# A change to a kernel

A Trainium2 kernel in Tile for eight cores. Each change is traced through the code before it is run; then its result is given, and at the end why.

## The inputs

From the reference program:

~~~python
kernel_name = 'mk_perceiver_d1_seqx_r4_5c6122'
~~~

The reference program's inputs, by name, type and shape, before any split over the cores:

~~~text
x: bfloat16 [8, 64, 256]
ctx_1024: bfloat16 [8, 1601, 256]
L0_xattn_Wq: bfloat16 [256, 256]
L0_xattn_bq: bfloat16 [256]
L0_xattn_Wk: bfloat16 [256, 256]
L0_xattn_bk: bfloat16 [256]
L0_xattn_Wv: bfloat16 [256, 256]
L0_xattn_bv: bfloat16 [256]
L0_xattn_Wo: bfloat16 [256, 256]
L0_xattn_bo: bfloat16 [256]
L0_attn_key: bfloat16 [4, 512, 256]
L0_attn_value: bfloat16 [4, 512, 256]
L0_attn_in_proj_weight: bfloat16 [768, 256]
L0_attn_out_proj_weight: bfloat16 [256, 256]
L0_ffn_Wg: bfloat16 [256, 8]
L0_ffn_bg: bfloat16 [8]
L0_ffn_W1: bfloat16 [8, 256, 1024]
L0_ffn_b1: bfloat16 [8, 1024]
L0_ffn_W2: bfloat16 [8, 1024, 256]
L0_ffn_b2: bfloat16 [8, 256]
~~~

## The kernel

This version passes the check below.

~~~python
from concourse import mybir
import concourse.bass as bass
BF = mybir.dt.bfloat16
F32 = mybir.dt.float32
ACT = mybir.ActivationFunctionType
ALU = mybir.AluOpType
AX = mybir.AxisListType
NCH = 13
GROUPS = ([0], [1, 2, 3], [4, 5, 6, 7], [8, 9, 10, 11], [12])
VGROUPS = ([0, 1], [2, 3], [4, 5], [6, 7], [8, 9], [10, 11], [12])
def input_shard_spec():
    b = (("core_a", "core_b", "hbm"), None, None)
    return {"x": b, "ctx_1024": b}
def kernel(tc, ins, outs):
    nc = tc.nc
    out = outs[0]
    with (
        tc.sbuf_pool(name="const", bufs=1) as cp,
        tc.sbuf_pool(name="big", bufs=1) as bp,
        tc.sbuf_pool(name="work", bufs=3) as wp,
        tc.psum_pool(name="ps_s", bufs=4) as ps_s,
        tc.psum_pool(name="ps_a", bufs=1) as ps_a,
        tc.psum_pool(name="ps_m", bufs=3) as ps_m,
    ):
        body(tc, nc, ins, out, cp, bp, wp, ps_s, ps_a, ps_m)
def kp_of(ch):
    return 128 if ch < 12 else 65
def body(tc, nc, ins, out, cp, bp, wp, ps_s, ps_a, ps_m):
    V, S, P, T, D = nc.vector, nc.scalar, nc.gpsimd, nc.tensor, nc.sync
    order = tc.manual_schedule(engines={T.engine, V.engine, S.engine, P.engine})
    order.__enter__()
    wz = cp.tile([128, 128], BF, name="wz")
    V.memset(wz[:], 0.0)
    bq = cp.tile([128, 256], BF, name="bq")
    V.memset(bq[:], 0.0)
    ident = cp.tile([128, 128], BF, name="ident")
    V.memset(ident[:], 0.0)
    ones = cp.tile([128, 128], BF, name="ones")
    V.memset(ones[:], 1.0)
    bmask = cp.tile([128, 8, 64], BF, name="bmask")
    V.memset(bmask[:], 0.25)
    eps = cp.tile([128, 1], F32, name="eps")
    V.memset(eps[:], 1e-5)
    va, va_t = {}, {}
    for sub in VGROUPS:
        t = bp.tile([128, 2, 16, 17], BF, name=f"va{sub[0]}")
        V.memset(t[:, :, :, 16:17], 1.0)
        va_t[sub[0]] = t
        for i, ch in enumerate(sub):
            va[ch] = t[:, i]
    b2 = cp.tile([128, 256], BF, name="b2")
    V.memset(b2[:], 0.0)
    b1 = cp.tile([128, 8, 128], BF, name="b1")
    V.memset(b1[:], 0.0)
    def load_t(name, ap):
        t = bp.tile([128, 2, ap.shape[0]], BF, name=name)
        D.dma_start_transpose(out=t[:], in_=ap)
        return t
    x_sb = bp.tile([64, 256], BF, name="x_sb")
    D.dma_start(out=x_sb[:], in_=ins["x"][0])
    wk = bp.tile([128, 2, 256], BF, name="wk")
    S.dma_start(out=wk[:], in_=ins["L0_xattn_Wk"].rearrange("(c p) i -> p c i", p=128))
    wq = bp.tile([128, 2, 256], BF, name="wq")
    P.dma_start(out=wq[:], in_=ins["L0_xattn_Wq"].rearrange("(c p) i -> p c i", p=128))
    P.dma_start(out=bq[0:1], in_=ins["L0_xattn_bq"].rearrange("(o d) -> o d", o=1))
    bk = cp.tile([128, 2], BF, name="bk")
    with nc.allow_non_contiguous_dma(reason="256 bias values"):
        P.dma_start(out=bk[:], in_=ins["L0_xattn_bk"].rearrange("(c p) -> p c", p=128))
    bv = cp.tile([128, 256], BF, name="bv")
    P.dma_start(out=bv[:], in_=ins["L0_xattn_bv"].rearrange("(o d) -> o d", o=1).to_broadcast([128, 256]))
    S.preload_act_table_set("natural_log_exp_and_others")
    cin = ins["ctx_1024"][0]
    ctxT = {}
    lateT = {}
    ctxT[0] = load_t("ctxT0", cin[0:512])
    wvT = load_t("wvT", ins["L0_xattn_Wv"][:, :])
    ctxT[4] = load_t("ctxT4", cin[512:1024])
    ctxT[8] = bp.tile([128, 2, 592], BF, name="ctxT8")
    D.dma_start_transpose(out=ctxT[8][:, :, 0:576], in_=cin[1024:1600])
    with nc.allow_non_contiguous_dma(reason="the last key, transposed"):
        D.dma_start(out=ctxT[8][:, :, 576:577], in_=cin[1600:1601].rearrange("o (k p) -> p k o", p=128))
    w1, w2 = [], []
    def load_expert(e):
        a = bp.tile([128, 2, 1024], BF, name=f"w1_{e}")
        D.dma_start(out=a[:], in_=ins["L0_ffn_W1"][e].rearrange("(k p) h -> p k h", p=128))
        w1.append(a)
        a = bp.tile([128, 8, 256], BF, name=f"w2_{e}")
        D.dma_start(out=a[:], in_=ins["L0_ffn_W2"][e].rearrange("(j p) d -> p j d", p=128))
        w2.append(a)
    lateT["woT"] = load_t("woT", ins["L0_xattn_Wo"][:, :])
    load_expert(0)
    wiT = load_t("wiT", ins["L0_attn_in_proj_weight"][:, :])
    for i, n in enumerate(("wiqT", "wikT", "wivT")):
        lateT[n] = wiT[:, :, i * 256:(i + 1) * 256]
    load_expert(1)
    lateT["wo2T"] = load_t("wo2T", ins["L0_attn_out_proj_weight"][:, :])
    xbo = bp.tile([128, 256], BF, name="xbo")
    D.dma_start(out=xbo[0:64], in_=ins["x"][0])
    D.dma_start(out=xbo[64:128], in_=ins["L0_xattn_bo"].rearrange("(o d) -> o d", o=1).to_broadcast([64, 256]))
    wg = cp.tile([128, 2, 8], BF, name="wg")
    D.dma_start(out=wg[:], in_=ins["L0_ffn_Wg"].rearrange("(c p) e -> p c e", p=128))
    bg = cp.tile([128, 8], BF, name="bg")
    V.memset(bg[:], 0.0)
    D.dma_start(out=bg[0:1], in_=ins["L0_ffn_bg"].rearrange("(o d) -> o d", o=1))
    D.dma_start(out=b1[0:8], in_=ins["L0_ffn_b1"].rearrange("e (j p) -> j e p", p=128))
    D.dma_start(out=b2[0:8], in_=ins["L0_ffn_b2"][:, :])
    for e in range(2, 8):
        load_expert(e)
    P.affine_select(out=ident[:], in_=ident[:], compare_op=ALU.not_equal, fill=1.0, base=0,
                    pattern=[[-1, 128]], channel_multiplier=1)
    P.affine_select(out=bmask[:], in_=bmask[:], compare_op=ALU.is_ge, fill=0.0, base=0,
                    pattern=[[-16, 8], [0, 64]], channel_multiplier=1)
    P.affine_select(out=bmask[:], in_=bmask[:], compare_op=ALU.is_ge, fill=0.0, base=15,
                    pattern=[[16, 8], [0, 64]], channel_multiplier=-1)
    state = {"first": True, "safe": False}
    chk = cp.tile([128, 2, 16], F32, name="chk")
    def bank(dtype=F32, cols=512):
        return ps_m.tile([128, cols], dtype, tag="m", name="mbank")
    def copy(eng, o, i):
        if eng is S:
            S.activation(o, i, ACT.Copy)
        else:
            eng.tensor_copy(o, i)
    def transpose_w(src, name, eng):
        dst = bp.tile([128, 2, 256], BF, name=name)
        ps = bank(BF, 512)
        pv = ps[:].rearrange("p (k c o) -> p k c o", k=2, c=2)
        for k in range(2):
            for c in range(2):
                T.transpose(pv[:, k, c], src[:, c, k * 128:(k + 1) * 128], ident[:])
        copy(eng, dst[:].rearrange("p k o -> p (k o)"), ps[:])
        return dst
    def warm(n, dst=None):
        if state["safe"]:
            return
        if dst is None:
            ps = bank(F32, 128)
            for _ in range(n):
                T.matmul(ps[:], wz[:], wz[:], start=True, stop=True)
        else:
            for _ in range(n):
                T.matmul(dst[:, 0:128], wz[:], wz[:], start=False, stop=False, skip_group_check=True)
    def stats(xin):
        st = wp.tile([64, 6], F32, tag="st", name="st")
        V.bn_stats(st[:], xin)
        mv = wp.tile([64, 2], F32, tag="mv", name="mv")
        V.bn_aggr(mv[:], st[:])
        lv = wp.tile([64, 1], F32, tag="lv", name="lv")
        S.activation(lv[:], mv[:, 1:2], ACT.Ln, bias=eps[0:64])
        rs = wp.tile([64, 1], F32, tag="rs", name="rs")
        S.activation(rs[:], lv[:], ACT.Exp, scale=-0.5)
        xc = wp.tile([64, 256], BF, tag="xc", name="xc")
        V.tensor_scalar(xc[:], xin, mv[:, 0:1], None, op0=ALU.subtract)
        dg = wp.tile([64, 64], BF, tag="dg", name="dg")
        V.tensor_scalar(dg[:], ident[0:64, 0:64], rs[:], None, op0=ALU.mult)
        return xc, dg
    def xpose(xc_dg, name, dup=False):
        xc, dg = xc_dg
        ps = bank(F32, 128)
        pv = ps[:].rearrange("p (k t) -> p k t", k=2)
        for k in range(2):
            T.matmul(pv[:, k], xc[:, k * 128:(k + 1) * 128], dg[:], start=True, stop=True)
        xT = bp.tile([128, 2, 64], BF, name=name)
        V.tensor_copy(xT[:], pv)
        if not dup:
            return xT
        xd = bp.tile([128, 2, 2, 64], BF, name=name + "d")
        S.activation(xd[:], pv.unsqueeze(2).to_broadcast([128, 2, 2, 64]), ACT.Copy)
        return xT, xd
    def normalise(a, which):
        rm = wp.tile([128, 16], F32, tag="rm", name="rm")
        V.reciprocal(chk[:, which], a[:, :, 16])
        V.tensor_tensor(rm[:], chk[:, which], par[:].rearrange("p g a -> p (g a)"), op=ALU.mult)
        os = []
        for c in range(2):
            o = wp.tile([128, 8, 16], BF, tag=f"o{c}", name="o")
            V.tensor_tensor(o[:], a[:, 8 * c:8 * c + 8, 0:16], rm[:, 8 * c:8 * c + 8].unsqueeze(2).to_broadcast([128, 8, 16]), op=ALU.mult)
            os.append(o)
        return os
    def project(os, wT, X, first, dst=None):
        oT = []
        for c in range(2):
            ps = bank(F32, 64)
            T.matmul(ps[:], os[c][:].rearrange("p h d -> p (h d)"), i2[:, 0:64], start=True, stop=True)
            t = wp.tile([128, 64], BF, tag=f"oT{c}", name="oT")
            copy((S, V)[c], t[:], ps[:])
            oT.append(t)
        if first:
            T.matmul(X[:, 256:512], i2[:], xbo[:], start=True, stop=False, skip_group_check=True)
        else:
            warm(2, dst)
        for c in range(2):
            T.matmul(X[0:64, 256:512], oT[c][:], wT[:, c], start=False, stop=False, skip_group_check=True)
    KT = {}
    off = {ch: i * 128 for chs in GROUPS for i, ch in enumerate(chs)}
    def keysT(ch, k, n):
        g = min(ch // 4 * 4, 8)
        return ctxT[g][:, k, (ch - g) * 128:(ch - g) * 128 + n]
    acc = ps_a.tile([128, 16, 17], F32, tag="acc", name="acc")
    def next_s():
        return ps_s.tile([128, 512], F32, tag="s", name="s")
    bkf = cp.tile([128, 2], F32, name="bkf")
    def g_keys(chs, c, eng, ps=None):
        n = sum(kp_of(c) for c in chs)
        ps = bank() if ps is None else ps
        for k in range(2):
            T.matmul(ps[:, 0:n], wkT[:, k, c * 128:(c + 1) * 128], keysT(chs[0], k, n), start=(k == 0), stop=(k == 1))
        t = bp.tile([128, n], BF, name=f"KT{chs[0]}_{c}")
        if eng is S:
            S.activation(t[:], ps[:, 0:n], ACT.Identity, bias=bkf[:, c:c + 1])
        else:
            V.tensor_tensor(t[:], ps[:, 0:n], bk[:, c:c + 1].to_broadcast([128, n]), op=ALU.add)
        for ch in chs:
            KT[ch, c] = t
    def g_values(sub):
        kp = kp_of(sub[0])
        m = len(sub)
        ps = bank()
        pv = ps[:].rearrange("p (j h d) -> p j h d", j=2, d=16)
        for j, ch in enumerate(sub):
            for k in range(2):
                T.matmul(ps[0:kp, j * 256:(j + 1) * 256], keysT(ch, k, kp), wvT[:, k], start=(k == 0), stop=(k == 1))
        dst = va_t[sub[0]][0:kp, 0:m, :, 0:16]
        V.tensor_tensor(dst, pv[0:kp, 0:m],
                        bv[0:kp].rearrange("p (h d) -> p h d", d=16).unsqueeze(1).to_broadcast([kp, m, 16, 16]), op=ALU.add)
    def score(ch, c, dm=None):
        kp = kp_of(ch)
        ps = next_s()
        T.matmul(ps[0:kp], KT[ch, c][:, off[ch]:off[ch] + kp], qblk[c][:].rearrange("p h q -> p (h q)"), start=True, stop=(dm is None))
        if dm is not None:
            T.matmul(ps[0:kp], ones[:, 0:kp], dm[:].rearrange("p g q -> p (g q)"), start=False, stop=True)
        pt = wp.tile([128, 512], BF, tag="pt", bufs=6, name="pt")
        S.activation(pt[0:kp], ps[0:kp], ACT.Exp)
        return pt
    def pv_acc(acc, ch, c, pt):
        kp = kp_of(ch)
        for pp in range(4):
            g = c * 4 + pp
            T.matmul(acc[:, 2 * g:2 * g + 2].rearrange("p h d -> p (h d)"), pt[0:kp, pp * 128:(pp + 1) * 128],
                     va[ch][0:kp, 2 * g:2 * g + 2].rearrange("p h d -> p (h d)"),
                     start=state["first"], stop=(ch == 12), skip_group_check=True)
            state["first"] = False
    G = GROUPS
    warm(22)
    xn1 = stats(x_sb[:])
    wkT = transpose_w(wk, "wkT", V)
    wqT = transpose_w(wq, "wqT", S)
    S.activation(bkf[:], bk[:], ACT.Copy)
    xn1T = xpose(xn1, "xn1T")
    psq = bank(F32, 128)
    pqv = psq[:].rearrange("p (c t) -> p c t", c=2)
    for c in range(2):
        T.matmul(pqv[:, c], bq[:, c * 128:(c + 1) * 128], ones[:, 0:64], start=(c == 0), stop=False, skip_group_check=True)
    g_keys(G[0], 0, S, next_s())
    g_keys(G[0], 1, V, next_s())
    for c in range(2):
        for k in range(2):
            T.matmul(pqv[:, c], wqT[:, k, c * 128:(c + 1) * 128], xn1T[:, k], start=False, stop=(k == 1), skip_group_check=True)
    qT = bp.tile([128, 2, 64], BF, name="qT")
    copy(S, qT[:], pqv)
    g_keys(G[1], 0, S, next_s())
    qblk = []
    for c in range(2):
        qb = bp.tile([128, 8, 64], BF, name=f"qblk{c}")
        V.tensor_tensor(qb[:], qT[:, c].unsqueeze(1).to_broadcast([128, 8, 64]), bmask[:], op=ALU.mult)
        qblk.append(qb)
    g_values([0, 1])
    g_keys(G[1], 1, V, next_s())
    pmask = cp.tile([128, 2, 64], BF, name="pmask")
    P.tensor_tensor(pmask[:], bmask[:, 0:2], bmask[:, 2:4], op=ALU.add)
    P.tensor_tensor(pmask[:], pmask[:], bmask[:, 4:6], op=ALU.add)
    P.tensor_tensor(pmask[:], pmask[:], bmask[:, 6:8], op=ALU.add)
    par = cp.tile([128, 8, 2], F32, name="par")
    P.memset(par[:], 0.0)
    P.memset(par[0:64, :, 0:1], 1.0)
    P.memset(par[64:128, :, 1:2], 1.0)
    i2 = cp.tile([128, 128], BF, name="i2")
    P.memset(i2[:, 64:128], 0.0)
    P.tensor_tensor(i2[:, 0:64], ident[:, 0:64], ident[:, 64:128], op=ALU.add)
    cmask = cp.tile([64, 2, 64], BF, name="cmask")
    P.memset(cmask[:], 0.0)
    P.affine_select(out=cmask[:], in_=cmask[:], compare_op=ALU.is_ge, fill=-1e30, base=0,
                    pattern=[[0, 2], [1, 64]], channel_multiplier=-1)
    blk8 = cp.tile([128, 8, 64], BF, name="blk8")
    P.memset(blk8[:], 0.0)
    P.affine_select(out=blk8[:], in_=blk8[:], compare_op=ALU.not_equal, fill=1.0, base=0,
                    pattern=[[-1, 8], [0, 64]], channel_multiplier=1)
    sel8 = cp.tile([128, 8, 128], BF, name="sel8")
    P.memset(sel8[:], 0.0)
    P.affine_select(out=sel8[:], in_=sel8[:], compare_op=ALU.not_equal, fill=1.0, base=0,
                    pattern=[[-1, 8], [0, 128]], channel_multiplier=1)
    gt = cp.tile([128, 128], BF, name="gt")
    P.memset(gt[:], 0.0)
    v2 = bp.tile([128, 2, 8, 17], BF, name="v2")
    P.memset(v2[:], 0.0)
    P.memset(v2[0:64, 0, :, 16:17], 1.0)
    P.memset(v2[64:128, 1, :, 16:17], 1.0)
    def K(g, c):
        return lambda: g_keys(G[g], c, V)
    def Vp(*sub):
        return lambda: g_values(list(sub))
    fill = {
        0: [None, Vp(2, 3)],
        1: [None, K(2, 0), None, K(2, 1), None, Vp(4, 5)],
        2: [None, None, None, Vp(6, 7), None, K(3, 0), None, K(3, 1)],
        3: [Vp(8, 9), None, None, None, Vp(10, 11), K(4, 0), K(4, 1), None],
        4: [Vp(12), None],
    }
    pend = []
    for gi, chs in enumerate(GROUPS):
        steps = [(ch, c) for ch in chs for c in range(2)]
        for i, (ch, c) in enumerate(steps):
            pend.append((ch, c, score(ch, c)))
            f = fill[gi][i]
            if f:
                f()
            if len(pend) > 3:
                pv_acc(acc, *pend.pop(0))
    for p in pend:
        pv_acc(acc, *p)
    o1 = normalise(acc, 0)
    def masks():
        s2 = [next_s() for _ in range(4)]
        for c in range(2):
            for g in range(4):
                T.matmul(s2[g][64 * c:64 * c + 64, 0:128], ident[0:64, 0:64], cmask[:].rearrange("p h k -> p (h k)"),
                         start=True, stop=False, skip_group_check=True)
        return s2
    s2 = masks()
    warm(11, s2[3][:, 256:384])
    X = ps_a.tile([128, 512], F32, tag="acc", name="X")
    project(o1, lateT["woT"], X, True)
    mine = bp.tile([64, 256], BF, name="mine")
    def rest(X, s2):
        warm(21, s2[3][:, 256:384])
        xn2T, xn2d = xpose(stats(X[0:64, 256:512]), "xn2T", True)
        warm(6, s2[3][:, 256:384])
        psq = bank(F32, 128)
        pq = psq[:].rearrange("p (c t) -> p c t", c=2)
        psk = bank(F32, 128)
        pk = psk[:].rearrange("p (c t) -> p c t", c=2)
        for w, o in (("wiqT", pq), ("wikT", pk)):
            for c in range(2):
                for k in range(2):
                    T.matmul(o[:, c], lateT[w][:, k, c * 128:(c + 1) * 128], xn2T[:, k], start=(k == 0), stop=(k == 1))
        psv = bank(F32, 256)
        for k in range(2):
            T.matmul(psv[:], xn2d[:, k].rearrange("p i t -> p (i t)"), lateT["wivT"][:, k], start=(k == 0), stop=(k == 1))
        warm(3, s2[3][:, 256:384])
        qb2 = wp.tile([128, 2, 2, 64], BF, name="qb2")
        V.tensor_tensor(qb2[:], pq.unsqueeze(2).to_broadcast([128, 2, 2, 64]), pmask[:].unsqueeze(1).to_broadcast([128, 2, 2, 64]), op=ALU.mult)
        kT2 = wp.tile([128, 2, 64], BF, name="kT2")
        S.activation(kT2[:], pk, ACT.Copy)
        if state["safe"]:
            nm = wp.tile([128, 8], F32, name="nm")
            for c in range(2):
                for g in range(4):
                    ps = bank(F32, 64)
                    T.matmul(ps[:], cmask[:].rearrange("p h q -> p (h q)"), ident[0:64, 0:64], start=True, stop=False)
                    T.matmul(ps[:], qb2[32 * g:32 * g + 32, c].rearrange("p a q -> p (a q)"), kT2[32 * g:32 * g + 32, c],
                             start=False, stop=True)
                    i = 4 * c + g
                    V.tensor_reduce(nm[:, i:i + 1], ps[:], axis=AX.X, op=ALU.max, negate=True)
                    dm = wp.tile([128, 128], BF, tag="dm2", name="dm2")
                    V.tensor_scalar(dm[:], ident[:], nm[:, i:i + 1], None, op0=ALU.mult)
                    T.matmul(s2[g][64 * c:64 * c + 64, 0:128], ones[:, 0:64], dm[:], start=False, stop=False, skip_group_check=True)
        for g in range(4):
            for c in range(2):
                T.matmul(s2[g][64 * c:64 * c + 64, 0:128], kT2[32 * g:32 * g + 32, c],
                         qb2[32 * g:32 * g + 32, c].rearrange("p a q -> p (a q)"), start=False, stop=True, skip_group_check=True)
        warm(6)
        pvv = psv[:].rearrange("p (c h d) -> p c h d", c=2, d=16)
        V.tensor_copy(v2[0:64, 0, :, 0:16], pvv[0:64, 0])
        V.tensor_copy(v2[64:128, 1, :, 0:16], pvv[64:128, 1])
        acc2 = bank(F32, 272)[:].rearrange("p (h d) -> p h d", d=17)
        for g in range(4):
            p2 = wp.tile([128, 128], BF, tag="p2", bufs=4, name="p2")
            S.activation(p2[:], s2[g][:, 0:128], ACT.Exp)
            for c in range(2):
                h = 8 * c + 2 * g
                T.matmul(acc2[:, h:h + 2].rearrange("p h d -> p (h d)"), p2[:],
                         v2[:, c, 2 * g:2 * g + 2].rearrange("p h d -> p (h d)"), start=True, stop=True)
        o2 = normalise(acc2, 1)
        if not state["safe"]:
            good = wp.tile([128, 2, 2, 16], BF, name="good")
            P.tensor_scalar(good[:, 0], chk[:], 2.0 ** 60, None, op0=ALU.is_le)
            P.tensor_scalar(good[:, 1], chk[:], 2.0 ** -60, None, op0=ALU.is_ge)
            flag = cp.tile([1, 1], mybir.dt.int32, name="flag")
        hbanks = {}
        def bias(e, ps):
            hbanks[e] = ps
            T.matmul(ps[:], b1[:, e], blk8[:].rearrange("p j t -> p (j t)"), start=True, stop=False, skip_group_check=True)
        bias(0, next_s())
        bias(1, next_s())
        if not state["safe"]:
            psf = bank(F32, 64)
            T.matmul(psf[:], ones[:], good[:].rearrange("p a b h -> p (a b h)"), start=True, stop=True)
            mn = wp.tile([1, 1], F32, name="mn")
            V.tensor_reduce(mn[:], psf[0:1], axis=AX.X, op=ALU.min)
            V.tensor_scalar(flag[:], mn[:], 127.5, None, op0=ALU.is_lt)
        warm(2, hbanks[1])
        project(o2, lateT["wo2T"], X, False, hbanks[1])
        bias(2, next_s())
        bias(3, next_s())
        bias(4, bank())
        bias(5, bank())
        warm(6, hbanks[5])
        st3 = stats(X[0:64, 256:512])
        xn3T = xpose(st3, "xn3T")
        def up(e):
            if e not in hbanks:
                bias(e, next_s())
            ps = hbanks[e]
            for j in range(8):
                for k in range(2):
                    T.matmul(ps[:, j * 64:(j + 1) * 64], w1[e][:, k, j * 128:(j + 1) * 128], xn3T[:, k],
                             start=False, stop=(k == 1), skip_group_check=True)
        def down(e):
            h = wp.tile([128, 8, 64], BF, tag="h", name="h")
            S.activation(h[:].rearrange("p j t -> p (j t)"), hbanks[e][:], ACT.Gelu)
            hg = wp.tile([128, 8, 64], BF, tag="hg", name="hg")
            V.tensor_tensor(hg[:], h[:], gb[:, e].unsqueeze(1).to_broadcast([128, 8, 64]), op=ALU.mult)
            for c in range(2):
                for j in range(8):
                    T.matmul(yps[c], w2[e][:, j, c * 128:(c + 1) * 128], hg[:, j],
                             start=False, stop=(e == 7 and j == 7), skip_group_check=True)
        warm(5, hbanks[5])
        psl = bank(F32, 8)
        T.matmul(psl[0:64], ones[:, 0:64], bg[:], start=True, stop=False)
        for k in range(2):
            T.matmul(psl[0:64], xn3T[:, k], wg[:, k], start=False, stop=(k == 1))
        up(0)
        up(1)
        m8 = wp.tile([64, 8], F32, name="m8")
        V.max(m8[:], psl[0:64])
        nm1 = wp.tile([64, 1], F32, name="nm1")
        V.tensor_scalar(nm1[:], m8[:, 0:1], -1.0, None, op0=ALU.mult)
        ex = wp.tile([64, 8], F32, name="ex")
        sm = wp.tile([64, 1], F32, name="sm")
        S.activation(ex[:], psl[0:64], ACT.Exp, bias=nm1[:], accum_out=sm[:])
        sel = wp.tile([64, 8], F32, name="sel")
        V.tensor_scalar(sel[:], psl[0:64], m8[:, 1:2], None, op0=ALU.is_ge)
        V.reciprocal(sm[:], sm[:])
        V.scalar_tensor_tensor(gt[0:64, 0:8], ex[:], sm[:], sel[:], op0=ALU.mult, op1=ALU.mult)
        up(2)
        psgt = bank(F32, 64)
        T.matmul(psgt[:], gt[:], ident[:, 0:64], start=True, stop=True)
        gT = wp.tile([128, 64], BF, name="gT")
        V.tensor_copy(gT[:], psgt[:])
        up(3)
        psg = bank(F32, 512)
        for e in range(8):
            T.matmul(psg[:, e * 64:(e + 1) * 64], sel8[:, e], gT[:], start=True, stop=True)
        gb = wp.tile([128, 8, 64], BF, name="gb")
        psgv = psg[:].rearrange("p (e t) -> p e t", e=8)
        V.tensor_copy(gb[:, 0:2], psgv[:, 0:2])
        yps = [X[:, 0:64], X[:, 64:128]]
        for c in range(2):
            T.matmul(yps[c], b2[:, c * 128:(c + 1) * 128], gT[:], start=False, stop=False, skip_group_check=True)
        up(4)
        up(5)
        down(0)
        V.tensor_copy(gb[:, 2:8], psgv[:, 2:8])
        for e in range(1, 8):
            down(e)
            if e + 5 < 8:
                up(e + 5)
        yT = wp.tile([128, 2, 64], BF, name="yT")
        V.tensor_copy(yT[:].rearrange("p c t -> p (c t)"), X[:, 0:128])
        for c in range(2):
            T.matmul(X[0:64, 256 + c * 128:384 + c * 128], yT[:, c], ident[:], start=False, stop=(c == 1), skip_group_check=True)
        if not state["safe"]:
            state["unsafe"] = nc.values_load(flag[:], min_val=0, max_val=1)
        V.tensor_copy(mine[:], X[0:64, 256:512])
    rest(X, s2)
    order.__exit__(None, None, None)
    def cross_safe():
        dms = []
        for c in range(2):
            mx = wp.tile([128, 4, len(GROUPS)], F32, tag="mx", name="mx")
            for gi, chs in enumerate(GROUPS):
                n = sum(kp_of(ch) for ch in chs)
                for pp in range(4):
                    ps = bank()
                    T.matmul(ps[:, 0:n], qblk[c][:, 2 * pp:2 * pp + 2].rearrange("p h q -> p (h q)"), KT[chs[0], c][:], start=True, stop=True)
                    V.tensor_reduce(mx[:, pp, gi:gi + 1], ps[:, 0:n], axis=AX.X, op=ALU.max)
            nm = wp.tile([128, 4], F32, tag="nmx", name="nmx")
            V.tensor_reduce(nm[:], mx[:], axis=AX.X, op=ALU.max, negate=True)
            dm = bp.tile([128, 4, 128], BF, name=f"dm{c}")
            for pp in range(4):
                V.tensor_scalar(dm[:, pp], ident[:], nm[:, pp:pp + 1], None, op0=ALU.mult)
            dms.append(dm)
        acc = ps_a.tile([128, 16, 17], F32, tag="acc", name="acc3")
        state["first"] = True
        for ch in range(NCH):
            for c in range(2):
                pv_acc(acc, ch, c, score(ch, c, dms[c]))
        os = normalise(acc, 0)
        X = ps_a.tile([128, 512], F32, tag="acc", name="Xs")
        project(os, lateT["woT"], X, True)
        return X
    state["safe"] = True
    with tc.If(state["unsafe"], preferred_fallthrough_block=False):
        rest(cross_safe(), masks())
    every = bp.tile([64, 8, 256], BF, name="every")
    with tc.collective(replica_groups=[list(range(8))], shared_outs=[every[:]], sems=1) as cc:
        (recv,) = cc.sems
        cc.remote_dma_broadcast_einops(every[:], mine[:], remote_sem=recv, repeat="R p f -> S p R f")
        cc.wait_inc(recv, 16, acquire=[every[:]])
    D.dma_start(out=out.rearrange("r p f -> p r f"), in_=every[:])
~~~

## The check

Each version is built for the chip and then run in the instruction-level simulator with its race detector on. The run must end, and the outputs must be finite and agree with the reference within bounds. A version can fail by a data race, a semaphore race, a deadlock, NaN or inf, wrong values, a read of memory that it has not written, or a refusal by the build. The simulator fills memory that was never written with NaN and refuses most reads of bytes that still belong to an earlier tile. Tile gives a tile its slot at its first write; tiles of one tag take their slots in the order in which the code first writes them, while other ready work may be reordered; a deadlock over slots is found when the kernel is built.

## Change 1, to the kernel above

~~~diff
--- before.py
+++ after.py
@@ -31,8 +31,8 @@
     order.__enter__()
     wz = cp.tile([128, 128], BF, name="wz")
     V.memset(wz[:], 0.0)
-    bq = cp.tile([128, 256], BF, name="bq")
-    V.memset(bq[:], 0.0)
+    bqk = cp.tile([128, 2, 256], BF, name="bqk")
+    V.memset(bqk[:], 0.0)
     ident = cp.tile([128, 128], BF, name="ident")
     V.memset(ident[:], 0.0)
     ones = cp.tile([128, 128], BF, name="ones")
@@ -62,10 +62,8 @@
     S.dma_start(out=wk[:], in_=ins["L0_xattn_Wk"].rearrange("(c p) i -> p c i", p=128))
     wq = bp.tile([128, 2, 256], BF, name="wq")
     P.dma_start(out=wq[:], in_=ins["L0_xattn_Wq"].rearrange("(c p) i -> p c i", p=128))
-    P.dma_start(out=bq[0:1], in_=ins["L0_xattn_bq"].rearrange("(o d) -> o d", o=1))
-    bk = cp.tile([128, 2], BF, name="bk")
-    with nc.allow_non_contiguous_dma(reason="256 bias values"):
-        P.dma_start(out=bk[:], in_=ins["L0_xattn_bk"].rearrange("(c p) -> p c", p=128))
+    P.dma_start(out=bqk[0:1, 0], in_=ins["L0_xattn_bq"].rearrange("(o d) -> o d", o=1))
+    P.dma_start(out=bqk[0:1, 1], in_=ins["L0_xattn_bk"].rearrange("(o d) -> o d", o=1))
     bv = cp.tile([128, 256], BF, name="bv")
     P.dma_start(out=bv[:], in_=ins["L0_xattn_bv"].rearrange("(o d) -> o d", o=1).to_broadcast([128, 256]))
     S.preload_act_table_set("natural_log_exp_and_others")
@@ -113,9 +111,11 @@
     P.affine_select(out=bmask[:], in_=bmask[:], compare_op=ALU.is_ge, fill=0.0, base=15,
                     pattern=[[16, 8], [0, 64]], channel_multiplier=-1)
     state = {"first": True, "safe": False}
-    chk = cp.tile([128, 2, 16], F32, name="chk")
+    chk = cp.tile([128, 2, 8], F32, name="chk")
     def bank(dtype=F32, cols=512):
         return ps_m.tile([128, cols], dtype, tag="m", name="mbank")
+    def heads(w, c):
+        return w.rearrange("p (a j d) -> p j a d", a=2, d=16)[:, 4 * c:4 * c + 4]
     def copy(eng, o, i):
         if eng is S:
             S.activation(o, i, ACT.Copy)
@@ -168,35 +168,27 @@
         S.activation(xd[:], pv.unsqueeze(2).to_broadcast([128, 2, 2, 64]), ACT.Copy)
         return xT, xd
     def normalise(a, which):
-        rm = wp.tile([128, 16], F32, tag="rm", name="rm")
-        V.reciprocal(chk[:, which], a[:, :, 16])
-        V.tensor_tensor(rm[:], chk[:, which], par[:].rearrange("p g a -> p (g a)"), op=ALU.mult)
-        os = []
-        for c in range(2):
-            o = wp.tile([128, 8, 16], BF, tag=f"o{c}", name="o")
-            V.tensor_tensor(o[:], a[:, 8 * c:8 * c + 8, 0:16], rm[:, 8 * c:8 * c + 8].unsqueeze(2).to_broadcast([128, 8, 16]), op=ALU.mult)
-            os.append(o)
-        return os
-    def project(os, wT, X, first, dst=None):
-        oT = []
-        for c in range(2):
-            ps = bank(F32, 64)
-            T.matmul(ps[:], os[c][:].rearrange("p h d -> p (h d)"), i2[:, 0:64], start=True, stop=True)
-            t = wp.tile([128, 64], BF, tag=f"oT{c}", name="oT")
-            copy((S, V)[c], t[:], ps[:])
-            oT.append(t)
+        V.reciprocal(chk[:, which], a[:, :, 0, 16])
+        o = wp.tile([128, 8, 16], BF, tag="o", name="o")
+        for i in range(2):
+            rows = slice(64 * i, 64 * i + 64)
+            V.tensor_tensor(o[rows], a[rows, :, i, 0:16], chk[rows, which].unsqueeze(2).to_broadcast([64, 8, 16]), op=ALU.mult)
+        return o
+    def project(o, wT, X, first):
+        ps = bank(F32, 128)
+        T.matmul(ps[:], o[:].rearrange("p j d -> p (j d)"), ident[:], start=True, stop=True)
+        oT = wp.tile([128, 128], BF, tag="oT", name="oT")
+        V.tensor_copy(oT[:], ps[:])
         if first:
             T.matmul(X[:, 256:512], i2[:], xbo[:], start=True, stop=False, skip_group_check=True)
-        else:
-            warm(2, dst)
-        for c in range(2):
-            T.matmul(X[0:64, 256:512], oT[c][:], wT[:, c], start=False, stop=False, skip_group_check=True)
+        for i in range(2):
+            T.matmul(X[0:64, 256:512], oT[:, 64 * i:64 * i + 64], wT[:, i], start=False, stop=False, skip_group_check=True)
     KT = {}
     off = {ch: i * 128 for chs in GROUPS for i, ch in enumerate(chs)}
     def keysT(ch, k, n):
         g = min(ch // 4 * 4, 8)
         return ctxT[g][:, k, (ch - g) * 128:(ch - g) * 128 + n]
-    acc = ps_a.tile([128, 16, 17], F32, tag="acc", name="acc")
+    acc = ps_a.tile([128, 8, 2, 17], F32, tag="acc", name="acc")
     def next_s():
         return ps_s.tile([128, 512], F32, tag="s", name="s")
     bkf = cp.tile([128, 2], F32, name="bkf")
@@ -204,12 +196,12 @@
         n = sum(kp_of(c) for c in chs)
         ps = bank() if ps is None else ps
         for k in range(2):
-            T.matmul(ps[:, 0:n], wkT[:, k, c * 128:(c + 1) * 128], keysT(chs[0], k, n), start=(k == 0), stop=(k == 1))
+            T.matmul(ps[:, 0:n], heads(wkT[:, k], c), keysT(chs[0], k, n), start=(k == 0), stop=(k == 1))
         t = bp.tile([128, n], BF, name=f"KT{chs[0]}_{c}")
         if eng is S:
             S.activation(t[:], ps[:, 0:n], ACT.Identity, bias=bkf[:, c:c + 1])
         else:
-            V.tensor_tensor(t[:], ps[:, 0:n], bk[:, c:c + 1].to_broadcast([128, n]), op=ALU.add)
+            V.tensor_tensor(t[:], ps[:, 0:n], bkf[:, c:c + 1].to_broadcast([128, n]), op=ALU.add)
         for ch in chs:
             KT[ch, c] = t
     def g_values(sub):
@@ -236,8 +228,8 @@
         kp = kp_of(ch)
         for pp in range(4):
             g = c * 4 + pp
-            T.matmul(acc[:, 2 * g:2 * g + 2].rearrange("p h d -> p (h d)"), pt[0:kp, pp * 128:(pp + 1) * 128],
-                     va[ch][0:kp, 2 * g:2 * g + 2].rearrange("p h d -> p (h d)"),
+            T.matmul(acc[:, g].rearrange("p i e -> p (i e)"), pt[0:kp, pp * 128:(pp + 1) * 128],
+                     va[ch][0:kp].rearrange("p (i j) e -> p j i e", i=2)[:, g],
                      start=state["first"], stop=(ch == 12), skip_group_check=True)
             state["first"] = False
     G = GROUPS
@@ -245,17 +237,20 @@
     xn1 = stats(x_sb[:])
     wkT = transpose_w(wk, "wkT", V)
     wqT = transpose_w(wq, "wqT", S)
-    S.activation(bkf[:], bk[:], ACT.Copy)
+    psb = bank(F32, 2)
+    for c in range(2):
+        T.matmul(psb[:, c:c + 1], heads(bqk[:, 1], c), ones[:, 0:1], start=True, stop=True)
+    S.activation(bkf[:], psb[:], ACT.Copy)
     xn1T = xpose(xn1, "xn1T")
     psq = bank(F32, 128)
     pqv = psq[:].rearrange("p (c t) -> p c t", c=2)
     for c in range(2):
-        T.matmul(pqv[:, c], bq[:, c * 128:(c + 1) * 128], ones[:, 0:64], start=(c == 0), stop=False, skip_group_check=True)
+        T.matmul(pqv[:, c], heads(bqk[:, 0], c), ones[:, 0:64], start=(c == 0), stop=False, skip_group_check=True)
     g_keys(G[0], 0, S, next_s())
     g_keys(G[0], 1, V, next_s())
     for c in range(2):
         for k in range(2):
-            T.matmul(pqv[:, c], wqT[:, k, c * 128:(c + 1) * 128], xn1T[:, k], start=False, stop=(k == 1), skip_group_check=True)
+            T.matmul(pqv[:, c], heads(wqT[:, k], c), xn1T[:, k], start=False, stop=(k == 1), skip_group_check=True)
     qT = bp.tile([128, 2, 64], BF, name="qT")
     copy(S, qT[:], pqv)
     g_keys(G[1], 0, S, next_s())
@@ -270,10 +265,6 @@
     P.tensor_tensor(pmask[:], bmask[:, 0:2], bmask[:, 2:4], op=ALU.add)
     P.tensor_tensor(pmask[:], pmask[:], bmask[:, 4:6], op=ALU.add)
     P.tensor_tensor(pmask[:], pmask[:], bmask[:, 6:8], op=ALU.add)
-    par = cp.tile([128, 8, 2], F32, name="par")
-    P.memset(par[:], 0.0)
-    P.memset(par[0:64, :, 0:1], 1.0)
-    P.memset(par[64:128, :, 1:2], 1.0)
     i2 = cp.tile([128, 128], BF, name="i2")
     P.memset(i2[:, 64:128], 0.0)
     P.tensor_tensor(i2[:, 0:64], ident[:, 0:64], ident[:, 64:128], op=ALU.add)
@@ -293,8 +284,8 @@
     P.memset(gt[:], 0.0)
     v2 = bp.tile([128, 2, 8, 17], BF, name="v2")
     P.memset(v2[:], 0.0)
-    P.memset(v2[0:64, 0, :, 16:17], 1.0)
-    P.memset(v2[64:128, 1, :, 16:17], 1.0)
+    P.memset(v2[0:64, :, 0:4, 16:17], 1.0)
+    P.memset(v2[64:128, :, 4:8, 16:17], 1.0)
     def K(g, c):
         return lambda: g_keys(G[g], c, V)
     def Vp(*sub):
@@ -342,7 +333,7 @@
         for w, o in (("wiqT", pq), ("wikT", pk)):
             for c in range(2):
                 for k in range(2):
-                    T.matmul(o[:, c], lateT[w][:, k, c * 128:(c + 1) * 128], xn2T[:, k], start=(k == 0), stop=(k == 1))
+                    T.matmul(o[:, c], heads(lateT[w][:, k], c), xn2T[:, k], start=(k == 0), stop=(k == 1))
         psv = bank(F32, 256)
         for k in range(2):
             T.matmul(psv[:], xn2d[:, k].rearrange("p i t -> p (i t)"), lateT["wivT"][:, k], start=(k == 0), stop=(k == 1))
@@ -369,20 +360,18 @@
                 T.matmul(s2[g][64 * c:64 * c + 64, 0:128], kT2[32 * g:32 * g + 32, c],
                          qb2[32 * g:32 * g + 32, c].rearrange("p a q -> p (a q)"), start=False, stop=True, skip_group_check=True)
         warm(6)
-        pvv = psv[:].rearrange("p (c h d) -> p c h d", c=2, d=16)
-        V.tensor_copy(v2[0:64, 0, :, 0:16], pvv[0:64, 0])
-        V.tensor_copy(v2[64:128, 1, :, 0:16], pvv[64:128, 1])
-        acc2 = bank(F32, 272)[:].rearrange("p (h d) -> p h d", d=17)
+        pvv = psv[:].rearrange("p (a j d) -> p a j d", a=2, d=16)
+        V.tensor_copy(v2[0:64, :, 0:4, 0:16], pvv[0:64, :, 0:4])
+        V.tensor_copy(v2[64:128, :, 4:8, 0:16], pvv[64:128, :, 4:8])
+        acc2 = bank(F32, 272)[:].rearrange("p (j a e) -> p j a e", a=2, e=17)
         for g in range(4):
             p2 = wp.tile([128, 128], BF, tag="p2", bufs=4, name="p2")
             S.activation(p2[:], s2[g][:, 0:128], ACT.Exp)
             for c in range(2):
-                h = 8 * c + 2 * g
-                T.matmul(acc2[:, h:h + 2].rearrange("p h d -> p (h d)"), p2[:],
-                         v2[:, c, 2 * g:2 * g + 2].rearrange("p h d -> p (h d)"), start=True, stop=True)
+                T.matmul(acc2[:, 4 * c + g].rearrange("p a e -> p (a e)"), p2[:], v2[:, :, 4 * c + g], start=True, stop=True)
         o2 = normalise(acc2, 1)
         if not state["safe"]:
-            good = wp.tile([128, 2, 2, 16], BF, name="good")
+            good = wp.tile([128, 2, 2, 8], BF, name="good")
             P.tensor_scalar(good[:, 0], chk[:], 2.0 ** 60, None, op0=ALU.is_le)
             P.tensor_scalar(good[:, 1], chk[:], 2.0 ** -60, None, op0=ALU.is_ge)
             flag = cp.tile([1, 1], mybir.dt.int32, name="flag")
@@ -393,13 +382,13 @@
         bias(0, next_s())
         bias(1, next_s())
         if not state["safe"]:
-            psf = bank(F32, 64)
+            psf = bank(F32, 32)
             T.matmul(psf[:], ones[:], good[:].rearrange("p a b h -> p (a b h)"), start=True, stop=True)
             mn = wp.tile([1, 1], F32, name="mn")
             V.tensor_reduce(mn[:], psf[0:1], axis=AX.X, op=ALU.min)
             V.tensor_scalar(flag[:], mn[:], 127.5, None, op0=ALU.is_lt)
         warm(2, hbanks[1])
-        project(o2, lateT["wo2T"], X, False, hbanks[1])
+        project(o2, lateT["wo2T"], X, False)
         bias(2, next_s())
         bias(3, next_s())
         bias(4, bank())
@@ -490,7 +479,7 @@
             for pp in range(4):
                 V.tensor_scalar(dm[:, pp], ident[:], nm[:, pp:pp + 1], None, op0=ALU.mult)
             dms.append(dm)
-        acc = ps_a.tile([128, 16, 17], F32, tag="acc", name="acc3")
+        acc = ps_a.tile([128, 8, 2, 17], F32, tag="acc", name="acc3")
         state["first"] = True
         for ch in range(NCH):
             for c in range(2):
~~~

### Trace

**Step 1. The diff in order.**
- Hunk 1: `bq` [128,256] becomes `bqk` [128,2,256] BF, zeroed by V.
- Hunk 2: `bk` goes. Two P-queue DMAs write `bqk[0:1, 0]` and `bqk[0:1, 1]`.
- Hunk 3: `chk` shrinks to [128,2,8]. `heads(w, c)` is added, a permuted view of 256 columns.
- Hunk 4: `normalise` returns one `o` [128,8,16] (tag "o"). `project` uses one bank and one `oT`, and drops its `warm(2, dst)`. `acc` becomes [128,8,2,17].
- Hunk 5: `g_keys` takes a `heads` stationary, and V adds `bkf` instead of `bk`.
- Hunk 6: `pv_acc` writes `acc[:, g]` from a strided `va` view.
- Hunk 7: `psb`, a new tag "m" bank, feeds `bkf`. The q bias and q projection use `heads`.
- Hunks 8 and 9: `par` goes, and the ones of `v2` move.
- Hunks 10 and 11: self-attention q/k use `heads`. The `v2` copies, `acc2` view and `good` change.
- Hunks 12 to 14: `psf` has 32 columns, `project` loses an argument, `acc3` is reshaped.

**Step 2. What does `heads` select?** `w.rearrange("p (a j d) -> p j a d", a=2, d=16)` gives j=8, with element steps j:16, a:128, d:1. `[:, 4 * c:4 * c + 4]` leaves [128,4,2,16], which is 128 columns. For c=0 the 16-wide blocks are heads 0, 8, 1, 9, 2, 10, 3, 11. For c=1 they are 4, 12, 5, 13, 6, 14, 7, 15. Block 2·pp+a of chunk c is therefore head 8a+j with j=4c+pp. The largest column is 128+7·16+15=255, inside the 256.

**Step 3. Do q, k and both biases carry the same permutation?** K uses `heads(wkT[:, k], c)`, q uses `heads(wqT[:, k], c)`, and the biases use `heads(bqk[:, 0], c)` and `heads(bqk[:, 1], c)`. All four agree. `bmask` separates 16-row blocks by position alone, so `qblk` still isolates one head per block. `wvT` and `bv` stay in natural order, so `va[ch]` keeps natural heads.

**Step 4. Cross attention, by hand.** At c=0, pp=0, g=0: columns 0..63 of `pt` are head 0 and columns 64..127 are head 8. `va[ch][0:kp].rearrange("p (i j) e -> p j i e", i=2)[:, g]` is [kp,2,17] with i stepping 136 elements, heads 0 and 8. The output `acc[:, 0]` is 34 columns. At c=0, pp=3, g=3 the pair is 3 and 11 on both sides. At c=1, pp=3, g=7 it is 7 and 15. Chunk 12 has kp=65 and reads the same view of rows 0..64, which `g_values([12])` and the ones memset wrote. Only the first matmul has start true. It clears the bank's bits, so each other group's first write overwrites and later chunks add, which is the Trainium skill's PSUM rule for groups on disjoint columns.

**Step 5. Normalisation.** Is column i=0 the right denominator for rows 64..127? Both 17-wide halves end in a ones column, so `a[row, j, 0, 16]` and `a[row, j, 1, 16]` are the same row sum of `pt`. Rows 0..63 give head j and rows 64..127 give head 8+j. The loop writes `o[rows]` from `a[rows, :, i, 0:16]`: i=0 takes head j for the top rows, i=1 takes head 8+j for the bottom. All 128 rows of `o` are written. Each V instruction has one PSUM tensor and one SBUF tensor starting at the same partition, so neither the two-PSUM-input limit nor the quadrant hang applies. The removed `par` mask only discarded off-diagonal halves whose value columns are now never read, and no other line names `par`.

**Step 6. Projection.** `o` as stationary against `ident[:]` gives ps[(j d), (i q)], 128 by 128. `oT[:, 64 * i:64 * i + 64]` is then features 128i+16j+d for 64 queries, matching `wT[:, i]`, which holds input features 128i to 128i+127 by `load_t`. The output is [64,256] on `X[0:64, 256:512]`. The first call still opens X with `i2`/`xbo`, and i2 survives. All three call sites pass four arguments.

**Step 7. The new bias path.** Is every byte of `bqk` written before it is read? `V.memset(bqk[:], 0.0)` covers it, and the two DMAs fill row 0. Tile orders these overlapping accesses. The product with `ones[:, 0:1]` therefore equals the bias itself. The second start in `psb` clears bits, not data, and column 0 has already finished accumulating. S reads both columns into `bkf` before either `g_keys` use, and Tile tracks that edge. V then adds fp32 PSUM and fp32 SBUF. No remaining line names `bk` or `bq`.

**Step 8. Could the extra bank jam tag "m" under the fixed engine order?** Three slots: warm, wkT, wqT, then `psb` takes warm's slot, free once its matmuls finish. The xpose bank needs V's wkT copy, and `psq` needs S's wqT copy. S's order is Ln, Exp, wqT copy, `bkf`; V's is xc, dg, wkT copy, xT. None waits on a later T instruction. Later, `project` takes one bank instead of two, so the count only falls there. While hbanks 4 and 5 hold two slots, the remaining users are unchanged.

**Step 9. Self-attention.** `s2[g]` rows 64c.. come from block pair g of chunk c, hence heads j=4c+g and 8+j. `pmask` separates even and odd blocks, so it selects a. For c=0, g=2, `v2[:, :, 2]` has rows 0..63 filled (j below 4) and rows 64..127 zero. For c=1, g=3, j=7, only rows 64..127 are filled. `pvv` is "p (a j d)", natural heads, so `v2[p, a, j]` is head 8a+j. The ones follow the same row split. `acc2[:, j]` holds 34 columns; 8·34=272 fits its bank.

**Step 10. The guard and safe path.** `good` is [128,2,2,8], and `good[:, 0]` matches `chk` [128,2,8]. Flattened it is 32, the width of `psf`. Both halves of `chk` are written by the two normalise calls. A good column still sums to 128, above 127.5. `cross_safe` works per block and per row, so the relabelling passes through, and `acc3` has the new shape.

**Step 11. Operand legality.** Does the PE take the unflattened views? The stationary view has three free dimensions and 128 elements, the moving view two and 34. The SBUF page of the Trainium skill gives operands a 4-D step/count layout, and every partition step here is one row. The counts match the outputs: 128 rows, 34 columns. Whether the matmul builder insists on equal rank between a [kp,2,17] moving operand and a flattened output is not shown by the printed lines; this stays a residual doubt, not a finding.

**Step 12. Weighing.** No fault was found in the head order, coverage, PSUM bits or slots. The riskiest new access is the strided `va` read in `pv_acc`. It is closed by `"p (i j) e -> p j i e", i=2` pairing heads g and 8+g exactly as `heads` does. The remaining risk is a build refusal of the multi-dimensional matmul operands. The forecast is a pass.

Verdict before the run: it passes the check (chance of passing: 85 in 100).

### Result

The version was refused by the build.

~~~text
AssertionError: matmul: the stationary operand (lhsT) lowers to [[512, 128], [16, 4], [128, 2], [1, 16]], which must be a [K, M] pattern with exactly one free dimension (got 4 dims including the partition dim); slice or rearrange lhsT so its free dims merge (the compiler back end: "RHS AP can only have one free dimension")
~~~

## Trying a fix

The message says that the stationary operand of a matmul lowers to four dimensions, [[512, 128], [16, 4], [128, 2], [1, 16]], where one free dimension is allowed. That is `heads` of change 1: sixteen columns, a jump of 128 for `a`, a step of 16 for `j`. A row of 512 elements fits `bqk`, `wkT` and `wqT` alike; `psb` reads `heads(bqk[:, 1], c)` first in the code. `lateT[w][:, k]` has the same slip with a longer row. Slicing cannot merge these dimensions, because heads j and 8+j lie 128 apart. A repair can store the columns in (j a d) order, so that a chunk is 128 contiguous columns. The weight evacuation in `transpose_w`, the bias DMAs and a Pool copy of the two self-attention weights can do so, and every product keeps its meaning.

~~~diff
--- before.py
+++ after.py
@@ -63,6 +63,8 @@
     wq = bp.tile([128, 2, 256], BF, name="wq")
     P.dma_start(out=wq[:], in_=ins["L0_xattn_Wq"].rearrange("(c p) i -> p c i", p=128))
-    P.dma_start(out=bqk[0:1, 0], in_=ins["L0_xattn_bq"].rearrange("(o d) -> o d", o=1))
-    P.dma_start(out=bqk[0:1, 1], in_=ins["L0_xattn_bk"].rearrange("(o d) -> o d", o=1))
+    for i, n in enumerate(("L0_xattn_bq", "L0_xattn_bk")):
+        for a in range(2):
+            P.dma_start(out=bqk[0:1, i].rearrange("p (j a d) -> p j a d", a=2, d=16)[:, :, a],
+                        in_=ins[n].rearrange("(o a j d) -> o a j d", o=1, a=2, d=16)[:, a])
     bv = cp.tile([128, 256], BF, name="bv")
     P.dma_start(out=bv[:], in_=ins["L0_xattn_bv"].rearrange("(o d) -> o d", o=1).to_broadcast([128, 256]))
@@ -116,5 +118,7 @@
         return ps_m.tile([128, cols], dtype, tag="m", name="mbank")
     def heads(w, c):
-        return w.rearrange("p (a j d) -> p j a d", a=2, d=16)[:, 4 * c:4 * c + 4]
+        return w[:, c * 128:(c + 1) * 128]
+    def pair_heads(copier, dst, src):
+        copier(dst.rearrange("p (j a d) -> p j a d", a=2, d=16), src.rearrange("p (a j d) -> p j a d", a=2, d=16))
     def copy(eng, o, i):
         if eng is S:
@@ -129,5 +133,6 @@
             for c in range(2):
                 T.transpose(pv[:, k, c], src[:, c, k * 128:(k + 1) * 128], ident[:])
-        copy(eng, dst[:].rearrange("p k o -> p (k o)"), ps[:])
+        for k in range(2):
+            pair_heads(lambda o, i: copy(eng, o, i), dst[:, k], ps[:, k * 256:(k + 1) * 256])
         return dst
     def warm(n, dst=None):
@@ -287,4 +292,9 @@
     P.memset(v2[0:64, :, 0:4, 16:17], 1.0)
     P.memset(v2[64:128, :, 4:8, 16:17], 1.0)
+    for n in ("wiqT", "wikT"):
+        wp_t = bp.tile([128, 2, 256], BF, name=f"{n}p")
+        for k in range(2):
+            pair_heads(P.tensor_copy, wp_t[:, k], lateT[n][:, k])
+        lateT[n] = wp_t
     def K(g, c):
         return lambda: g_keys(G[g], c, V)
~~~

Every stationary operand made by `heads` is now one run of 128 columns, in the order that the trace relies on. The two added tiles cost 2048 bytes per partition. The copies have three free dimensions, as `xd` already does, and Pool waits for `wiT` only after every mask is written. The main risks are a refusal of the strided bias DMAs and the moving operands of shape [kp, 2, 17] against flattened outputs, which the first refusal hid. Chance of passing: 80 in 100.

The patched version passed the check.

The run confirms that the build takes the patched operands and the moving [kp, 2, 17] views, and that outputs agree; the patched version was not run on a chip. The patch cures the fault and keeps all of change 1's pairing. It gives up two 1024-byte tiles per partition, four Pool copies, two further bias DMAs and one evacuation per weight more. No hunk was tested alone.

## Why change 1 failed

The build's message gives the rule: a matmul's stationary operand must be a [K, M] pattern with exactly one free dimension. Two neighbouring dimensions merge only where the outer step equals the inner step times its count, and `heads` never meets that.

Before the change, these stationary operands were slices of 128 contiguous columns, such as `wkT[:, k, c * 128:(c + 1) * 128]`.

On a chip. The build refuses this version, so no program exists and nothing reaches a chip.

The trace in hindsight. Step 11 went wrong. It wrote "The stationary view has three free dimensions and 128 elements" and closed that with "4-D step/count layout". That SBUF passage bounds the encoding of an engine operand in general. It was taken as leave for a stationary operand with several free dimensions, where the builder asks for exactly one.

The doubt that step 11 kept went to the moving view [kp,2,17]. Step 12 did name a build refusal of multi-dimensional matmul operands as the remaining risk, but it wrongly called the strided `va` read the riskiest new access and forecast a pass. The patched version keeps that view in `pv_acc`, so it was harmless.

The printed code held a hint. The earlier kernel flattens multi-dimensional stationary operands, as in `os[c][:].rearrange("p h d -> p (h d)")`, or slices 128 contiguous columns, as in `bq[:, c * 128:(c + 1) * 128]`. Testing whether the free steps could merge takes one line. Step 2 had those three steps and did not ask.

The head order recounted in steps 2 and 3 holds, and the patched version relies on it. Step 1 miscounts the diff: it has 13 hunks, not 14, since the `psf` and `project` lines share the twelfth and `acc3` is the thirteenth. That slip did not affect the verdict.

To carry over. When a change feeds a permuted view to a matmul as the stationary operand, multiply out step times count and check that the free dims merge into one. A moving operand that builds with two free dims, as `va` does here, says nothing about the stationary one.
